# Attention values taken from the transposed keys, modulation reduced to gate rows, and the early schedule rearranged

A Trainium2 kernel in Tile, reviewed for correctness before it was run.

## The reference

~~~python
import numpy as np
import jax
import jax.numpy as jnp
def _softmax(x, axis=-1):
    return jax.nn.softmax(x, axis=axis)
def _gelu(x):
    return jax.nn.gelu(x, approximate=True)
def _silu(x):
    return jax.nn.silu(x)
def _sigmoid(x):
    return jax.nn.sigmoid(x)
def _layernorm(x, axis=-1, eps=1e-05):
    m = jnp.mean(x, axis=axis, keepdims=True)
    v = jnp.var(x, axis=axis, keepdims=True)
    return (x - m) / jnp.sqrt(v + eps)
def _scatter_add(tgt, idx, src, axis=0):
    return tgt.at[idx].add(src)
def _segment_sum(src, seg, n):
    return jax.ops.segment_sum(src, seg, n)
kernel_name = 'mk_adaln_d1_jaxref_r8_e8062f'
def setup_inputs(seed: int=0):
    np.random.seed(seed)
    _w = jnp.asarray
    def _L0_attn_setup():
        import jax, jax.numpy as jnp
        import numpy as np
        H = 16
        W = 32
        D_MODEL = 128
        D_FF = 512
        EPS = 1e-05
        def _layernorm(x, g, b):
            mu = jnp.mean(x, axis=-1, keepdims=True)
            var = jnp.mean(jnp.square(x - mu), axis=-1, keepdims=True)
            return (x - mu) * jax.lax.rsqrt(var + EPS) * g + b
        def _sliding_attn(q, k, v, w):
            B, Hh, S, d = q.shape
            nc = S // w
            qc = q.reshape(B, Hh, nc, w, d)
            kp = jnp.pad(k, ((0, 0), (0, 0), (w, w), (0, 0)))
            vp = jnp.pad(v, ((0, 0), (0, 0), (w, w), (0, 0)))
            idx = (jnp.arange(nc) * w)[:, None] + jnp.arange(3 * w)[None, :]
            kc = kp[:, :, idx, :]
            vc = vp[:, :, idx, :]
            scores = jnp.einsum('bhcqd,bhckd->bhcqk', qc, kc)
            q_pos = jnp.arange(nc)[:, None, None] * w + jnp.arange(w)[None, :, None]
            k_pos = jnp.arange(nc)[:, None, None] * w - w + jnp.arange(3 * w)[None, None, :]
            rel = k_pos - q_pos
            valid = (jnp.abs(rel) <= w) & (k_pos >= 0) & (k_pos < S)
            scores = jnp.where(valid[None, None], scores, jnp.float32(-1000000000.0))
            p = jax.nn.softmax(scores, axis=-1)
            out = jnp.einsum('bhcqk,bhckd->bhcqd', p, vc)
            return out.reshape(B, Hh, S, d)
        key = jax.random.key(seed)
        ks = jax.random.split(key, 8)
        B, S = (2, 512)
        src = jax.random.normal(ks[0], (B, S, D_MODEL), dtype=jnp.float32)
        ln1_g = jnp.ones((D_MODEL,), jnp.float32)
        ln1_b = jnp.zeros((D_MODEL,), jnp.float32)
        ln2_g = jnp.ones((D_MODEL,), jnp.float32)
        ln2_b = jnp.zeros((D_MODEL,), jnp.float32)
        W1 = jax.random.normal(ks[1], (D_MODEL, D_FF), jnp.float32) * 0.02
        b1 = jnp.zeros((D_FF,), jnp.float32)
        W2 = jax.random.normal(ks[2], (D_FF, D_MODEL), jnp.float32) * 0.02
        b2 = jnp.zeros((D_MODEL,), jnp.float32)
        return {'src': src, 'ln1_g': ln1_g, 'ln1_b': ln1_b, 'ln2_g': ln2_g, 'ln2_b': ln2_b, 'W1': W1, 'b1': b1, 'W2': W2, 'b2': b2}
    _L0_attn_in = _L0_attn_setup()
    def _L0_ffn_setup():
        import jax, jax.numpy as jnp
        import numpy as np
        TOP_K = 2
        def _ffn(x, w1, b1, w2, b2):
            h = jax.nn.gelu(x @ w1.T + b1, approximate=False)
            return h @ w2.T + b2
        key = jax.random.key(seed)
        ks = jax.random.split(key, 10)
        D, F, E = (128, 512, 8)
        s = 0.02
        return {'x': jax.random.normal(ks[0], (2, 512, D), dtype=jnp.float32), 'gate_w': jax.random.normal(ks[1], (E, D), dtype=jnp.float32) * s, 'w1': jax.random.normal(ks[2], (E, F, D), dtype=jnp.float32) * s, 'b1': jax.random.normal(ks[3], (E, F), dtype=jnp.float32) * s, 'w2': jax.random.normal(ks[4], (E, D, F), dtype=jnp.float32) * s, 'b2': jax.random.normal(ks[5], (E, D), dtype=jnp.float32) * s, 'sw1': jax.random.normal(ks[6], (F, D), dtype=jnp.float32) * s, 'sb1': jax.random.normal(ks[7], (F,), dtype=jnp.float32) * s, 'sw2': jax.random.normal(ks[8], (D, F), dtype=jnp.float32) * s, 'sb2': jax.random.normal(ks[9], (D,), dtype=jnp.float32) * s}
    _L0_ffn_in = _L0_ffn_setup()
    _L0_c = _w((lambda *s: np.random.randn(*s).astype(np.float32) * 0.05)(4, 128))
    _L0_wmod = _w((lambda *s: np.random.randn(*s).astype(np.float32) * 0.05)(128, 6 * 128) * 128 ** (-0.5))
    _d = {'L0_attn_src': _L0_attn_in['src'], 'L0_attn_ln1_g': _L0_attn_in['ln1_g'], 'L0_attn_ln1_b': _L0_attn_in['ln1_b'], 'L0_attn_ln2_g': _L0_attn_in['ln2_g'], 'L0_attn_ln2_b': _L0_attn_in['ln2_b'], 'L0_attn_W1': _L0_attn_in['W1'], 'L0_attn_b1': _L0_attn_in['b1'], 'L0_attn_W2': _L0_attn_in['W2'], 'L0_attn_b2': _L0_attn_in['b2'], 'L0_ffn_gate_w': _L0_ffn_in['gate_w'], 'L0_ffn_w1': _L0_ffn_in['w1'], 'L0_ffn_b1': _L0_ffn_in['b1'], 'L0_ffn_w2': _L0_ffn_in['w2'], 'L0_ffn_b2': _L0_ffn_in['b2'], 'L0_ffn_sw1': _L0_ffn_in['sw1'], 'L0_ffn_sb1': _L0_ffn_in['sb1'], 'L0_ffn_sw2': _L0_ffn_in['sw2'], 'L0_ffn_sb2': _L0_ffn_in['sb2'], 'L0_c': _L0_c, 'L0_wmod': _L0_wmod}
    _x0 = _d['L0_attn_src']
    _d['L0_attn_src'] = jax.random.normal(jax.random.fold_in(jax.random.key(seed), 1), (4, 1024, 128), dtype=_x0.dtype)
    del _x0
    return _d
def reference(L0_attn_src, L0_attn_ln1_g, L0_attn_ln1_b, L0_attn_ln2_g, L0_attn_ln2_b, L0_attn_W1, L0_attn_b1, L0_attn_W2, L0_attn_b2, L0_ffn_gate_w, L0_ffn_w1, L0_ffn_b1, L0_ffn_w2, L0_ffn_b2, L0_ffn_sw1, L0_ffn_sb1, L0_ffn_sw2, L0_ffn_sb2, L0_c, L0_wmod):
    def _L0_attn_ref(src, ln1_g, ln1_b, ln2_g, ln2_b, W1, b1, W2, b2):
        import jax, jax.numpy as jnp
        import numpy as np
        H = 16
        W = 32
        D_MODEL = 128
        D_FF = 512
        EPS = 1e-05
        def _layernorm(x, g, b):
            mu = jnp.mean(x, axis=-1, keepdims=True)
            var = jnp.mean(jnp.square(x - mu), axis=-1, keepdims=True)
            return (x - mu) * jax.lax.rsqrt(var + EPS) * g + b
        def _sliding_attn(q, k, v, w):
            B, Hh, S, d = q.shape
            nc = S // w
            qc = q.reshape(B, Hh, nc, w, d)
            kp = jnp.pad(k, ((0, 0), (0, 0), (w, w), (0, 0)))
            vp = jnp.pad(v, ((0, 0), (0, 0), (w, w), (0, 0)))
            idx = (jnp.arange(nc) * w)[:, None] + jnp.arange(3 * w)[None, :]
            kc = kp[:, :, idx, :]
            vc = vp[:, :, idx, :]
            scores = jnp.einsum('bhcqd,bhckd->bhcqk', qc, kc)
            q_pos = jnp.arange(nc)[:, None, None] * w + jnp.arange(w)[None, :, None]
            k_pos = jnp.arange(nc)[:, None, None] * w - w + jnp.arange(3 * w)[None, None, :]
            rel = k_pos - q_pos
            valid = (jnp.abs(rel) <= w) & (k_pos >= 0) & (k_pos < S)
            scores = jnp.where(valid[None, None], scores, jnp.float32(-1000000000.0))
            p = jax.nn.softmax(scores, axis=-1)
            out = jnp.einsum('bhcqk,bhckd->bhcqd', p, vc)
            return out.reshape(B, Hh, S, d)
        B, S, _ = src.shape
        d_head = D_MODEL // H
        qkv = src.reshape(B, S, H, d_head).transpose(0, 2, 1, 3)
        attn = _sliding_attn(qkv, qkv, qkv, W)
        attn = attn.transpose(0, 2, 1, 3).reshape(B, S, D_MODEL)
        x = _layernorm(src + attn, ln1_g, ln1_b)
        ff = jnp.maximum(x @ W1 + b1, 0.0) @ W2 + b2
        return _layernorm(x + ff, ln2_g, ln2_b)
    def _L0_ffn_ref(x, gate_w, w1, b1, w2, b2, sw1, sb1, sw2, sb2):
        import jax, jax.numpy as jnp
        import numpy as np
        TOP_K = 2
        def _ffn(x, w1, b1, w2, b2):
            h = jax.nn.gelu(x @ w1.T + b1, approximate=False)
            return h @ w2.T + b2
        B, S, D = x.shape
        E = gate_w.shape[0]
        xt = x.reshape(-1, D)
        scores = jax.nn.softmax(xt @ gate_w.T, axis=-1)
        topk_w, topk_idx = jax.lax.top_k(scores, TOP_K)
        out = jnp.zeros_like(xt)
        for e in range(E):
            we = jnp.sum(jnp.where(topk_idx == e, topk_w, 0.0), axis=-1)
            out = out + we[:, None] * _ffn(xt, w1[e], b1[e], w2[e], b2[e])
        out = out + _ffn(xt, sw1, sb1, sw2, sb2)
        return out.reshape(B, S, D)
    x = L0_attn_src
    mod = (_silu(L0_c) @ L0_wmod).reshape(L0_c.shape[0], 6, 1, -1)
    sa, ca, ga, sb, cb, gb = (mod[:, 0], mod[:, 1], mod[:, 2], mod[:, 3], mod[:, 4], mod[:, 5])
    ga = (2 * (ga >= 0) - 1) * jnp.maximum(jnp.abs(ga), 0.25)
    gb = (2 * (gb >= 0) - 1) * jnp.maximum(jnp.abs(gb), 0.25)
    h = _layernorm(x, axis=-1) * (1 + ca) + sa
    x = x + ga * _L0_attn_ref(h, L0_attn_ln1_g, L0_attn_ln1_b, L0_attn_ln2_g, L0_attn_ln2_b, L0_attn_W1, L0_attn_b1, L0_attn_W2, L0_attn_b2)
    h = _layernorm(x, axis=-1) * (1 + cb) + sb
    x = x + gb * _L0_ffn_ref(h, L0_ffn_gate_w, L0_ffn_w1, L0_ffn_b1, L0_ffn_w2, L0_ffn_b2, L0_ffn_sw1, L0_ffn_sb1, L0_ffn_sw2, L0_ffn_sb2)
    return x
_drawn_inputs = setup_inputs
def setup_inputs(seed=0):
    import zlib
    import numpy as np
    out = dict(_drawn_inputs(seed))
    spreads = {'L0_attn_ln1_g': (1.0, 0.2),
     'L0_attn_ln1_b': (0.0, 0.322),
     'L0_attn_ln2_g': (1.0, 0.2),
     'L0_attn_ln2_b': (0.0, 0.288),
     'L0_attn_b1': (0.0, 0.8),
     'L0_attn_b2': (0.0, 0.3)}
    factors = {'L0_attn_W1': 3.68,
     'L0_attn_W2': 2.909,
     'L0_ffn_gate_w': 8.0,
     'L0_ffn_w1': 8.0,
     'L0_ffn_b1': 8.0,
     'L0_ffn_w2': 8.0,
     'L0_ffn_b2': 22.552,
     'L0_ffn_sw1': 4.408,
     'L0_ffn_sb1': 8.0,
     'L0_ffn_sw2': 4.303,
     'L0_ffn_sb2': 8.0}
    for name, (base, spread) in spreads.items():
        noise = np.random.default_rng([zlib.crc32(name.encode()), seed]).standard_normal(out[name].shape)
        drawn = base * np.exp(spread * noise) if base else spread * noise
        out[name] = jnp.asarray(drawn.astype(out[name].dtype))
    for name, factor in factors.items():
        out[name] = (out[name] * factor).astype(out[name].dtype)
    return out
~~~

## The kernel before

This version passed the check below.

Parts that the change does not touch are left out, as marked.

~~~python
from contextlib import ExitStack
import concourse.bass as bass
import concourse.tile as tile
from concourse import mybir
from concourse._compat import with_exitstack
from concourse.masks import make_identity
F32 = mybir.dt.float32
BF16 = mybir.dt.bfloat16
I32 = mybir.dt.int32
AF = mybir.ActivationFunctionType
ALU = mybir.AluOpType
AX = mybir.AxisListType
P = 128
D = 128
B, S = 4, 1024
H, DH = 16, 8
W = 32
QT_N = 64
F = 512
NF = F // P
E = 8
BT = 4
GR = 256
NG = 2 * 4096 // GR + E - 1
LIST = 4096 + GR
ROWS = E * LIST + E * GR
WROW = F + NF * D + NF
TPB = S // P
NT = B * TPB
NBLK = NT // BT
EPS = 1e-5
MASKED = -1e9
# ... lines 33 to 51 left out
):
    nc = tc.nc
    cp = ctx.enter_context(tc.tile_pool(name="const", bufs=1))
    def const(name, shape, dtype=F32):
        return cp.tile(shape, dtype, tag=name, name=name)
    one = ctx.enter_context(tc.tile_pool(name="one", bufs=1))
    two = ctx.enter_context(tc.tile_pool(name="two", bufs=2))
    small = ctx.enter_context(tc.tile_pool(name="small", bufs=3))
# ... lines 60 to 68 left out
    wm = two.tile([P, 6 * D], F32, tag="ex", name="wm", bufs=3)
# ... lines 70 to 100 left out
    psb = ctx.enter_context(tc.tile_pool(name="psb", bufs=3, space=bass.MemoryType.PSUM))
    pss = ctx.enter_context(tc.tile_pool(name="pss", bufs=1, space=bass.MemoryType.PSUM))
    shared_bank = ctx.enter_context(tc.tile_pool(name="psq", bufs=1, space=bass.MemoryType.PSUM)).tile(
# ... lines 104 to 111 left out
    def bank(name, shape=None):
        return pss.tile(shape or [P, 512], F32, tag="bank", name=name)
    def bcast(v, n=BT):
        return v.unsqueeze(1).to_broadcast([P, n, D])
    sc = const("sc", [P, B])
# ... lines 117 to 129 left out
    nc.vector.tensor_reduce(
        blk, ident.rearrange("p (g j d) -> p j g d", j=4, d=DH), AX.XY, ALU.max
    )
    RQ = QT_N + 3 * H
    seed = const("seed", [RQ, 3, P], BF16)
    shifts = [const(f"shift{v}", [RQ, H, P], BF16) for v in range(3)]
    starts_of = (0, -W, -2 * W)
    def mask_rows(rows, v):
        for sign in (1, -1):
            nc.gpsimd.affine_select(
                out=rows, in_=rows, pattern=[[sign, P]], compare_op=ALU.is_ge,
                fill=MASKED, base=W + sign * starts_of[v], channel_multiplier=-sign,
            )
    def make_seed():
# ... lines 144 to 149 left out
        for v in (1, 0, 2):
            mask_rows(seed[0:QT_N, v, :], v)
    def spread_seed(v, copy):
        rows = seed[0:QT_N, v, :].unsqueeze(1).to_broadcast([QT_N, H, P])
        heads_rows = seed[QT_N:RQ, 0, 0:H].unsqueeze(2).to_broadcast([3 * H, H, P])
        copy(shifts[v][0:QT_N, :, :], rows)
        copy(shifts[v][QT_N:RQ, :, :], heads_rows)
    seed2 = const("seed2", [P, 3, P], BF16)[QT_N:P, :, :]
    def make_seed2():
        nc.gpsimd.memset(seed2, 0.0)
        for v in range(3):
            mask_rows(seed2[:, v, :], v)
    v9s = [const(f"v9{i}", [P, TPB, H, DH + 1]) for i in range(2)]
    we = const("we", [P, NT, E + 1])
    tri = const("tri", [P, E, E])
    npads = [const(f"npad{i}", [P, RQ], BF16) for i in range(2)]
    h2t = const("h2t", [P, NT * P])
    SETS = 8
# ... lines 168 to 173 left out
    blank = two.tile([P, SETS, D + 2], F32, tag="wg", name="blank", bufs=4)
    def make_lists():
# ... lines 176 to 181 left out
        nc.gpsimd.iota(
            list_of, pattern=[[LIST, E]], base=0, channel_multiplier=0,
            allow_small_or_imprecise_dtypes=True,
        )
        nc.gpsimd.iota(
            place_of, pattern=[[2 * BT * P, NBLK], [P, BT]], base=0, channel_multiplier=1,
            allow_small_or_imprecise_dtypes=True,
        )
    def clear_lists(e):
        nc.gpsimd.iota(
            blank[:, :, D + 1], pattern=[[1, SETS]], base=2 * NT * P + e * SETS * P,
            channel_multiplier=SETS, allow_small_or_imprecise_dtypes=True,
        )
        r0 = min(e, E) * LIST + max(e - E, 0) * SETS * P
# ... lines 196 to 203 left out
    make_seed2()
    spread_seed(1, nc.vector.tensor_copy)
    spread_seed(0, nc.scalar.copy)
    stats = {}
    def measure(src, tag):
        st = small.tile([P, BT, 6], F32, tag="st", name=f"st_{tag}")
        mv = small.tile([P, BT, 2], F32, tag="mv", name=f"mv_{tag}")
        rs = small.tile([P, BT], F32, tag="rs", name=f"rs_{tag}")
        for t in range(BT):
            nc.vector.bn_stats(st[:, t, :], src[:, t, :])
        for t in range(BT):
            nc.vector.bn_aggr(mv[:, t, :], st[:, t, :])
        nc.gpsimd.tensor_scalar(rs, mv[:, :, 1], EPS, None, ALU.add)
        nc.gpsimd.tensor_tensor(rs, rs, nhalf, ALU.pow)
        stats[tag] = mv, rs
    def apply(dst, src, tag):
        mv, rs = stats.pop(tag)
        for t in range(BT):
            nc.vector.tensor_scalar(
                dst[:, t, :], src[:, t, :], mv[:, t, 0:1], rs[:, t : t + 1], ALU.subtract, ALU.mult
            )
    def wide_bank(name):
        return psb.tile([P, 2, 512], F32, tag="big", name=name)[:, 0, :]
    def turned(dst, src, scale, shift, name, space=bank):
        pt = space(name)
        for t in range(BT):
            nc.tensor.transpose(pt[:, t * P : (t + 1) * P], src[:, t, :], ident)
        nc.scalar.activation(dst, pt, AF.Identity, bias=shift, scale=scale)
    modt = const("modt", [P, 4, B])
    mod = const("mod", [P, B, 5, D])
    early = one.tile([P, NF * BT * P], F32, tag="hf", name="early")[0:B, :]
    raw = early[:, 0 : 6 * D].rearrange("b (a d) -> b a d", d=D)
    rows = early[:, 6 * D : 11 * D].rearrange("b (a d) -> b a d", d=D)
    pick = early[:, 11 * D : 15 * D].rearrange("b (a d) -> b a d", d=D)
    signs = one.tile([P, BT * P], F32, tag="x1t", name="signs")[0:B, :]
    signs = signs.rearrange("b (s a d) -> b s a d", s=2, d=D)
    def modulation_columns():
        pm = bank("pmt")
        for k, a in enumerate((0, 1, 3, 4)):
            nc.tensor.matmul(
                pm[:, k * B : (k + 1) * B], lhsT=wm[:, a * D : (a + 1) * D], rhs=sc,
                start=True, stop=True,
            )
        pm = pm[:, 0 : 4 * B].rearrange("p (k b) -> p k b", b=B)
        nc.vector.tensor_copy(modt, pm)
        for k in (1, 3):
            nc.vector.tensor_scalar(modt[:, k, :], modt[:, k, :], 1.0, None, ALU.add)
    def modulation_rows():
        for half in range(2):
            pm = bank(f"pmr{half}")[0:B, 0 : 3 * D]
            nc.tensor.matmul(
                pm, lhsT=sc, rhs=wm[:, half * 3 * D : (half + 1) * 3 * D], start=True, stop=True
            )
            nc.scalar.copy(raw[:, 3 * half : 3 * half + 3, :].rearrange("b a d -> b (a d)"), pm)
        g = raw.rearrange("b (h a) d -> b h a d", a=3)[:, :, 2, :]
        pos, neg = signs[:, 0, :, :], signs[:, 1, :, :]
        nc.vector.tensor_scalar(pos, g, 0.0, None, ALU.is_ge)
        nc.vector.tensor_scalar(neg, g, 0.0, None, ALU.is_lt)
        nc.vector.scalar_tensor_tensor(pos, g, 0.25, pos, ALU.max, ALU.mult)
        nc.vector.scalar_tensor_tensor(neg, g, -0.25, neg, ALU.min, ALU.mult)
        nc.vector.tensor_tensor(pos, pos, neg, ALU.add)
        nc.vector.tensor_scalar(rows[:, 0, :], raw[:, 1, :], 1.0, None, ALU.add)
        nc.vector.tensor_copy(rows[:, 1, :], raw[:, 0, :])
        for k in range(2):
            nc.vector.tensor_tensor(rows[:, 2 + k, :], pos[:, 0, :], gb2[:, k, :], ALU.mult)
        nc.vector.tensor_copy(rows[:, 4, :], pos[:, 1, :])
        nc.vector.tensor_copy(pick, ident[0:B, 0:B].unsqueeze(2).to_broadcast([B, B, P]))
    def modulation_spread(b):
        for k0, n in ((0, 3), (3, 2)):
            pm = bank(f"pms{b}_{k0}")[:, 0 : n * D]
            nc.tensor.matmul(
                pm, lhsT=pick[:, b, :], rhs=rows[:, k0 : k0 + n, :].rearrange("b a d -> b (a d)"),
                start=True, stop=True,
            )
            nc.scalar.copy(mod[:, b, k0 : k0 + n, :].rearrange("p a d -> p (a d)"), pm)
    heads = {}
    normed = {}
    def half_of(b, half):
        t0 = b * TPB + half * BT
        return xr[:, t0 : t0 + BT, :]
    def measure_x(b, half):
        measure(half_of(b, half), f"a{b}_{half}")
    def apply_x(b, half):
        if (b, half) == (0, 1):
            n4 = two.tile([P, BT, D], F32, tag="y", name="n4_0_1")
        else:
            n4 = one.tile([P, BT, D], F32, tag="n4", name=f"n4_{b}_{half}")
        apply(n4, half_of(b, half), f"a{b}_{half}")
        normed[b, half] = n4
    def keys(b, half):
        if half == 0:
            heads[b] = (
                two.tile([P, S], F32, tag="kt", name=f"kt{b}"),
                two.tile([P, 4, S], F32, tag="ks", name=f"ks{b}"),
                two.tile([P, 2 * TPB - 2, H, DH + 1], F32, tag="win", name=f"win{b}"),
            )
        kt, ks, _ = heads[b]
        cols = slice(half * BT * P, (half + 1) * BT * P)
        turned(
            kt[:, cols], normed[b, half], modt[:, 1, b : b + 1], modt[:, 0, b : b + 1],
            f"pk{b}_{half}",
        )
    def spread_keys(b, half, j):
        kt, ks, _ = heads[b]
        cols = slice(half * BT * P, (half + 1) * BT * P)
        if j < 2:
            nc.vector.tensor_scalar(ks[:, j, cols], kt[:, cols], blk[:, j : j + 1], None, ALU.mult)
        else:
            nc.scalar.activation(ks[:, j, cols], kt[:, cols], AF.Copy, scale=blk[:, j : j + 1])
    def make_v(b, half):
        n4 = normed.pop((b, half))
        v9 = v9s[b % 2]
        split = lambda v: v.rearrange("p t (h d) -> p t h d", d=DH)
        nc.gpsimd.tensor_tensor(n4, n4, bcast(mod[:, b, 0, :]), ALU.mult)
        nc.gpsimd.tensor_tensor(
            v9[:, half * BT : (half + 1) * BT, :, 0:DH], split(n4), split(bcast(mod[:, b, 1, :])),
            ALU.add,
        )
        if half:
            wins = heads[b][2].rearrange("p (t i) h d -> p i t (h d)", i=2)
            vf = v9.rearrange("p t h d -> p t (h d)")
            n = TPB - 1
            nc.sync.dma_start(wins[0 : P - W, 0, :, :], vf[W:P, 0:n, :])
            nc.sync.dma_start(wins[P - W : P, 0, :, :], vf[0:W, 1:TPB, :])
            nc.sync.dma_start(wins[0:W, 1, :, :], vf[P - W : P, 0:n, :])
            nc.sync.dma_start(wins[W:P, 1, :, :], vf[0 : P - W, 1:TPB, :])
    def window(t, qi):
        return min(max(t * P + qi * QT_N - W, 0), S - P)
    def offset(t, qi):
        return (t * P + qi * QT_N - window(t, qi)) // W
    def variant(t):
        return 0 if t == 0 else 2 if t == TPB - 1 else 1
    nms, nqs, exps, pos = {}, {}, {}, {}
    def scores(i):
        b, t = divmod(i, TPB)
        kt, ks, _ = heads[b]
        nm = small.tile([P, H], F32, tag="nm", name=f"nm{i}")
        ps = [psb.tile([P, 2, 4, P], F32, tag="big", name=f"s_{i}_{gp}") for gp in range(2)]
        for g in range(4):
            half, both = g % 2, variant(t) == 1
            own = slice(QT_N * half, QT_N * (half + 1))
            for qi in range(1 if both else 2):
                rows = (seed2 if half else seed[0:QT_N, :, :])[:, offset(t, qi), :]
                out = slice(0, P) if both else slice(qi * QT_N, (qi + 1) * QT_N)
                nc.tensor.matmul(
                    ps[g // 2][out, g % 2, :, :],
                    lhsT=twice[own, out], rhs=rows.unsqueeze(1).to_broadcast([QT_N, 4, P]),
                    start=True, stop=False, skip_group_check=True,
                )
        for qi in range(2):
            q0, k0 = t * P + qi * QT_N, window(t, qi)
            for g in range(4):
                rows = slice(32 * g, 32 * (g + 1))
                nc.tensor.matmul(
                    ps[g // 2][qi * QT_N : (qi + 1) * QT_N, g % 2, :, :],
                    lhsT=kt[rows, q0 : q0 + QT_N], rhs=ks[rows, :, k0 : k0 + P],
                    start=False, stop=True, skip_group_check=True,
                )
        for gp in range(2):
            nc.vector.tensor_reduce(
                nm[:, 8 * gp : 8 * gp + 8].rearrange("p (g j) -> p g j", g=2),
                ps[gp], AX.X, ALU.max, negate=True,
            )
        parts = npads[i % 2][:, QT_N:RQ].rearrange("p (s h) -> p s h", s=3)
        rest = small.tile([P, H], F32, tag="rest", name=f"rest{i}")
# ... lines 369 to 372 left out
    def maxima(i):
        pq = shared_bank[0:RQ, 320 + 64 * (i % 2) : 384 + 64 * (i % 2)].bitcast(BF16)
        nc.tensor.transpose(pq, npads[i % 2], identb)
        nqs[i] = two.tile([RQ, P], BF16, tag="nq", name=f"nq{i}")
        nc.scalar.copy(nqs[i], pq)
    def exponentials(i):
        b, t = divmod(i, TPB)
        kt, ks, _ = heads[b]
        nq = nqs.pop(i)
        ps = [psb.tile([P, 2, 4, 2, QT_N], F32, tag="big", name=f"st_{i}_{gp}") for gp in range(2)]
        for h in range(H):
            g, j = divmod(h, 4)
            if variant(t) == 1:
                nc.tensor.matmul(
                    ps[g // 2][:, g % 2, j, :, :].rearrange("p a q -> p (a q)"),
                    lhsT=shifts[1][:, h, :], rhs=nq,
                    start=j == 0, stop=False, skip_group_check=True,
                )
                continue
            for qi in range(2):
                which = offset(t, qi)
                nc.tensor.matmul(
                    ps[g // 2][:, g % 2, j, qi, :],
                    lhsT=shifts[which][:, h, :], rhs=nq[:, qi * QT_N : (qi + 1) * QT_N],
                    start=j == 0 and qi == 0, stop=False, skip_group_check=True,
                )
        for qi in range(2):
            q0, k0 = t * P + qi * QT_N, window(t, qi)
            for g in range(4):
                rows = slice(32 * g, 32 * (g + 1))
                nc.tensor.matmul(
                    ps[g // 2][:, g % 2, :, qi, :],
                    lhsT=kt[rows, k0 : k0 + P], rhs=ks[rows, :, q0 : q0 + QT_N],
                    start=False, stop=True, skip_group_check=True,
                )
        exps[i] = ps
    def evaluate(i, gp):
        ex = two.tile([P, 2, 4, 2, QT_N], F32, tag="ex", name=f"ex_{i}_{gp}", bufs=3)
# ... lines 411 to 413 left out
    def values(i, quarter):
        b, t = divmod(i, TPB)
        _, _, win = heads[b]
        v9 = v9s[b % 2]
        if quarter == 0:
            pos[i] = shared_bank[:, 160 * (i % 2) : 160 * (i % 2) + H * (DH + 1)].rearrange(
                "p (h d) -> p h d", d=DH + 1
            )
        o = pos[i]
        gp, g2 = divmod(quarter, 2)
        for j in range(4):
            h = 4 * quarter + j
            for qi in range(2):
                w = 2 * t + qi
                edge = w == 0 or w == 2 * TPB - 1
                v = v9[:, t, h, :] if edge else win[:, w - 1, h, :]
                nc.tensor.matmul(
                    o[qi * QT_N : (qi + 1) * QT_N, h, :],
                    lhsT=exps[i, gp][:, g2, j, qi, :], rhs=v,
                    start=True, stop=True, skip_group_check=True,
                )
        if quarter < 3:
            return
        if i % BT == 0:
            blocks[i // BT] = two.tile([P, BT, D], F32, tag="y", name=f"y{i // BT}")
        y = blocks[i // BT][:, i % BT, :].rearrange("p (h d) -> p h d", d=DH)
        rd = small.tile([P, H], F32, tag="rd", name=f"rd{i}")
        nc.vector.reciprocal(rd, o[:, :, DH])
        nc.vector.tensor_tensor(y, o[:, :, 0:DH], rd.unsqueeze(2).to_broadcast([P, H, DH]), ALU.mult)
        nc.gpsimd.tensor_tensor(y, y, v9[:, t, :, 0:DH], ALU.add)
    kept = {}
    def x_of(m):
        return xr[:, m * BT : (m + 1) * BT, :]
    def mod_of(m, k):
        return mod[:, m * BT // TPB, k, :]
    def measure_y(m):
        measure(blocks[m], f"b{m}")
    def apply_y(m):
        x1 = two.tile([P, BT, D], F32, tag="x1", name=f"x1_{m}")
        apply(x1, blocks.pop(m), f"b{m}")
        kept[m] = (x1,)
    def turn(m, space=bank):
        (x1,) = kept[m]
        x1t = one.tile([P, BT * P], F32, tag="x1t", name=f"x1t_{m}")
        turned(x1t, x1, g1t, b1t, f"px1_{m}", space)
        nc.gpsimd.tensor_tensor(x1, x1, bcast(g1), ALU.mult)
        nc.gpsimd.tensor_tensor(x1, x1, bcast(b1f), ALU.add)
        nc.gpsimd.tensor_tensor(x_of(m), x_of(m), bcast(mod_of(m, 3)), ALU.add)
        hf = one.tile([P, NF, BT * P], F32, tag="hf", name=f"hf_{m}")
        kept[m] = x1, x1t, hf
    def widen(m, c):
        x1, x1t, hf = kept[m]
        pf = bank(f"pf{m}_{c}")
        nc.tensor.matmul(pf, lhsT=f1[:, c * P : (c + 1) * P], rhs=x1t, start=True, stop=True)
        nc.scalar.activation(hf[:, c, :], pf, AF.Relu, bias=fb1[:, c : c + 1])
    def widen_pair(m, c0):
        _, x1t, hf = kept[m]
        pf = psb.tile([P, 2, BT * P], F32, tag="big", name=f"pf{m}_{c0}")
        for c in range(2):
            w = f1[:, (c0 + c) * P : (c0 + c + 1) * P]
            nc.tensor.matmul(pf[:, c, :], lhsT=w, rhs=x1t, start=True, stop=True)
        for c in range(2):
            bias = fb1[:, c0 + c : c0 + c + 1]
            nc.scalar.activation(hf[:, c0 + c, :], pf[:, c, :], AF.Relu, bias=bias)
    def narrow(m):
        x1, _, hf = kept[m]
        pg = bank(f"pg{m}", [P, BT, D])
        for t in range(BT):
            for c in range(NF):
                nc.tensor.matmul(
                    pg[:, t, :], lhsT=hf[:, c, t * P : (t + 1) * P], rhs=f2[:, c, :],
                    start=c == 0, stop=c == NF - 1,
                )
        kept[m] = x1, pg
    def add_ff(m):
        x1, pg = kept[m]
        nc.vector.tensor_tensor(x1, x1, pg, ALU.add)
    def measure_ff(m):
        measure(kept[m][0], f"c{m}")
    def apply_ff(m):
        x1, _ = kept[m]
        apply(x1, x1, f"c{m}")
        nc.gpsimd.tensor_tensor(x1, x1, bcast(mod_of(m, 2)), ALU.mult)
    def add_x(m):
        nc.vector.tensor_tensor(x_of(m), x_of(m), kept[m][0], ALU.add)
        measure(x_of(m), f"d{m}")
    def apply_x2(m):
        apply(kept[m][0], x_of(m), f"d{m}")
    def turn_again(m, space=bank):
        x1, _ = kept.pop(m)
        b = m * BT // TPB
        turned(
            h2t[:, m * BT * P : (m + 1) * BT * P], x1, modt[:, 3, b : b + 1], modt[:, 2, b : b + 1],
            f"ph{m}", space,
        )
    routing = {}
    def corner(name):
        return shared_bank
    def score_experts(m, space=bank):
        lg = space(f"pl{m}")[:, 0 : BT * E].rearrange("p (t e) -> p t e", e=E)
        for t in range(BT):
            cols = slice((m * BT + t) * P, (m * BT + t + 1) * P)
            nc.tensor.matmul(lg[:, t, :], lhsT=h2t[:, cols], rhs=gate, start=True, stop=True)
        routing[m] = lg
    def start_route(m):
        lg = routing[m]
        mx = small.tile([P, BT], F32, tag="mx", name=f"mx{m}")
        nc.vector.tensor_reduce(mx, lg, AX.X, ALU.max, negate=True)
        pr = small.tile([P, BT, E], F32, tag="pr", name=f"pr{m}")
        nc.vector.tensor_tensor(pr, lg, mx.unsqueeze(2).to_broadcast([P, BT, E]), ALU.add)
        routing[m] = pr
    def route_exp(m):
        nc.scalar.activation(routing[m], routing[m], AF.Exp)
    def route(m):
        pr = routing[m]
        sm = small.tile([P, BT], F32, tag="sm", name=f"sm{m}")
        nc.vector.tensor_reduce(sm, pr, AX.X, ALU.add)
        nc.vector.reciprocal(sm, sm)
        nc.vector.tensor_tensor(pr, pr, sm.unsqueeze(2).to_broadcast([P, BT, E]), ALU.mult)
        four = [P, BT, E, E]
        other, own = pr.unsqueeze(2).to_broadcast(four), pr.unsqueeze(3).to_broadcast(four)
        gt = small.tile(four, BF16, tag="gt", name=f"gt{m}", bufs=1)
        eq = small.tile(four, BF16, tag="eq", name=f"eq{m}", bufs=1)
        nc.vector.tensor_tensor(gt, other, own, ALU.is_gt)
        nc.vector.tensor_tensor(eq, other, own, ALU.is_equal)
        nc.vector.tensor_tensor(eq, eq, tri.unsqueeze(1).to_broadcast(four), ALU.mult)
        nc.vector.tensor_tensor(gt, gt, eq, ALU.add)
        rk = small.tile([P, BT, E], F32, tag="rk", name=f"rk{m}")
        nc.vector.tensor_reduce(rk, gt, AX.X, ALU.add)
        nc.vector.scalar_tensor_tensor(
            we[:, m * BT : (m + 1) * BT, 0:E], rk, 2.0, pr, ALU.is_lt, ALU.mult
        )
        mine = small.tile([P, BT, E], BF16, tag="mine", name=f"mine{m}", bufs=2)
        nc.vector.tensor_scalar(mine, rk, 2.0, None, ALU.is_lt)
        upto = small.tile([P, BT + 1, E], BF16, tag="upto", name=f"upto{m}", bufs=2)
        if m == 0:
# ... lines 550 to 552 left out
        for t in range(BT):
            nc.vector.tensor_tensor(upto[:, t + 1, :], upto[:, t, :], mine[:, t, :], ALU.add)
        counted[m] = upto
        routing[m] = rk, pr, mine
    counted, listed = {}, {}
    def turn_back(m, space=bank):
        pt = space(f"pb{m}")
        for t in range(BT):
            cols = slice((m * BT + t) * P, (m * BT + t + 1) * P)
            nc.tensor.transpose(pt[:, t * P : (t + 1) * P], h2t[:, cols], ident)
        pt = pt.rearrange("p (t d) -> p t d", d=D)
        rows2 = [
            two.tile([P, BT, D + 2], F32, tag=f"row{k}", name=f"row{m}_{k}") for k in range(2)
        ]
        for k in range(2):
            nc.scalar.copy(rows2[k][:, :, 0:D], pt)
        listed[m] = rows2
    def count(m, space=bank):
        _, _, mine = routing[m]
        pc = space(f"pc{m}")[:, 0 : BT * E]
        flat = lambda v: v.rearrange("p t e -> p (t e)")
        nc.tensor.matmul(pc, lhsT=tri_p, rhs=flat(mine), start=True, stop=False)
        nc.tensor.matmul(pc, lhsT=ones_p, rhs=flat(counted[m][:, 0:BT, :]), start=False, stop=True)
        routing[m] = (*routing[m], pc.rearrange("p (t e) -> p t e", e=E))
    def locate(m):
        rk, pr, _, pc = routing[m]
        at_row = small.tile([P, BT, E], F32, tag="at_row", name=f"at_row{m}")
        nc.vector.tensor_tensor(
            at_row, pc, list_of.unsqueeze(1).to_broadcast([P, BT, E]), ALU.add
        )
        routing[m] = rk, pr, at_row
    def address(m):
        rk, pr, at_row = routing.pop(m)
        rowf = small.tile([P, 2, BT], F32, tag="rowf", name=f"rowf{m}")
        for k in range(2):
            row = listed[m][k]
            for v, dst in ((at_row, rowf[:, k, :]), (pr, row[:, :, D])):
                own = small.tile([P, BT, E], F32, tag="own", name=f"own{m}_{k}")
                nc.vector.scalar_tensor_tensor(own, rk, float(k), v, ALU.is_equal, ALU.mult)
                nc.vector.tensor_reduce(dst, own, AX.X, ALU.add)
            nc.vector.tensor_scalar(
                row[:, :, D + 1], place_of[:, m * BT : (m + 1) * BT], float(k * BT * P), None,
                ALU.add,
            )
        listed[m] = listed[m], rowf
# ... lines 598 to 601 left out
    def send(m, t):
        rows2, rowf = listed[m]
        for k in range(2):
            rowi = small.tile([P, 1], I32, tag="rowi", name=f"rowi{m}_{t}_{k}")
# ... lines 606 to 612 left out
    def start_map():
        big = two.tile([P, 2016], F32, tag="win", name="map")
# ... lines 615 to 622 left out
    def make_map():
# ... lines 624 to 659 left out
        nc.vector.tensor_tensor(
            own, own, origin.unsqueeze(1).to_broadcast([P, NG, E + 1]), ALU.mult
        )
        begin = big[:, 968 : 968 + 2 * NG].rearrange("p (k g) -> p k g", k=2)
        nc.vector.tensor_reduce(begin[:, 0, :], own, AX.X, ALU.add)
        nc.vector.scalar_tensor_tensor(
            begin[:, 0, :], number, float(GR), begin[:, 0, :], ALU.mult, ALU.add
        )
        nc.vector.tensor_scalar(
            begin[:, 1, :], whose, float(E - 1), float(P), ALU.min, ALU.mult
        )
        nc.vector.tensor_copy(begins, begin)
    begins = const("begins", [P, 2, NG], I32)
    fetched = {}
    def fetch(g):
        row = nc.sync.value_load(begins[0:1, 0, g : g + 1], min_val=0, max_val=ROWS - GR)
        whose = nc.sync.value_load(begins[0:1, 1, g : g + 1], min_val=0, max_val=(E - 1) * P)
        xg = two.tile([P, GR // P, D + 2], F32, tag="xg", name=f"xg{g}", bufs=6)
# ... lines 678 to 680 left out
        if g == 0:
            for inst in sent:
                tc.add_manual_dep(
                    get.ins, inst.name,
                    mybir.DependencyInfo(mybir.DependencyClass.Sync, mybir.DependencyReason.DATA),
                    reason="all rows of the lists are there",
                )
        wg = two.tile([P, WROW], F32, tag="wg", name=f"wg{g}", bufs=4)
# ... lines 689 to 691 left out
    def turn_rows(g):
        xg, _ = fetched[g]
        pt = shared_bank[:, 0:GR]
        for j in range(GR // P):
            nc.tensor.transpose(pt[:, j * P : (j + 1) * P], xg[:, j, 0:D], ident)
        xt = two.tile([P, GR], F32, tag="xt", name=f"xt{g}")
        nc.scalar.copy(xt, pt)
        turned_rows[g] = xt
    def group_up(g):
        _, wg = fetched[g]
        xt = turned_rows.pop(g)
        hg = two.tile([P, NF, GR], F32, tag="ks", name=f"hg{g}")
        ph = psb.tile([P, NF, GR], F32, tag="big", name=f"ph{g}")
        for c in range(NF):
            nc.tensor.matmul(
                ph[:, c, :], lhsT=wg[:, c * P : (c + 1) * P], rhs=xt, start=True, stop=True
            )
        for c in range(NF):
# ... lines 710 to 713 left out
    def group_down(g):
        xg, wg = fetched.pop(g)
        hg = hidden.pop(g)
        py = bank(f"pyg{g}", [P, GR // P, D])
        for j in range(GR // P):
            for c in range(NF):
                nc.tensor.matmul(
                    py[:, j, :], lhsT=hg[:, c, j * P : (j + 1) * P],
                    rhs=wg[:, F + c * D : F + (c + 1) * D], start=c == 0, stop=c == NF - 1,
                )
        yg = two.tile([P, GR // P, D], F32, tag="yg", name=f"yg{g}", bufs=3)
        for j in range(GR // P):
            nc.vector.tensor_scalar(yg[:, j, :], py[:, j, :], xg[:, j, D : D + 1], None, ALU.mult)
        for j in range(GR // P):
            to = small.tile([P, 1], I32, tag="to", name=f"to{g}_{j}")
            nc.gpsimd.tensor_copy(to, xg[:, j, D + 1 : D + 2])
            go_out = nc.gpsimd.indirect_dma_start(
                out=results, out_offset=bass.IndirectOffsetOnAxis(ap=to, axis=0),
                in_=yg[:, j, :], in_offset=None,
            )
            alone(go_out.ins, "results", "a result has a place of its own, or one nobody reads")
            arrived.append(go_out.ins)
    read_back = {}
    def read(m):
        if m % 4 == 0:
            read_back[m // 4] = two.tile([P, 4, 2, BT, D], F32, tag="ks", name=f"back{m}")
# ... lines 740 to 743 left out
        )
        if m == 0:
            for inst in arrived:
                tc.add_manual_dep(
                    get.ins, inst.name,
                    mybir.DependencyInfo(mybir.DependencyClass.Sync, mybir.DependencyReason.DATA),
                    reason="all results are there",
                )
    def combine(m):
        b = m * BT // TPB
        y0, y1 = (read_back[m // 4][:, m % 4, k, :, :] for k in range(2))
        nc.vector.tensor_tensor(y0, y0, y1, ALU.add)
        nc.gpsimd.tensor_tensor(y0, y0, bcast(mod[:, b, 4, :]), ALU.mult)
        if m:
            finish(m - 1)
    def finish(m):
        b, half = divmod(m, TPB // BT)
        xs = x_of(m)
        nc.vector.tensor_tensor(xs, xs, read_back[m // 4][:, m % 4, 0, :, :], ALU.add)
        nc.sync.dma_start(out_v[b][:, half * BT : (half + 1) * BT, :], xs)
    def up(m):
        hg = two.tile([P, NF, BT * P], F32, tag="ks", name=f"hs{m}")
        for c0 in range(0, NF, 2):
            ph = psb.tile([P, 2, BT * P], F32, tag="big", name=f"phs{m}_{c0}")
            for c in range(c0, c0 + 2):
                nc.tensor.matmul(
                    ph[:, c - c0, :], lhsT=ws[:, c * P : (c + 1) * P],
                    rhs=h2t[:, m * BT * P : (m + 1) * BT * P], start=True, stop=True,
                )
            for c in range(c0, c0 + 2):
# ... lines 774 to 779 left out
    def weigh(m):
        pw = shared_bank[0 : E + 1, :]
        for t in range(BT):
            nc.tensor.transpose(pw[:, t * P : (t + 1) * P], we[:, m * BT + t, :], ident)
        if m % 2 == 0:
            weights[m // 2] = two.tile([E + 1, 2, BT * P], F32, tag="kt", name=f"wt{m}")
        nc.vector.tensor_copy(weights[m // 2][:, m % 2, :], pw)
    def down(m):
        hg = hidden.pop((m, "shared"))
        wt = weights[m // 2][:, m % 2, :]
        py = bank(f"py{m}", [P, BT, D])
        for t in range(BT):
            nc.tensor.matmul(
                py[:, t, :], lhsT=wt[:, t * P : (t + 1) * P], rhs=b2e, start=t == 0, stop=False,
                skip_group_check=True,
            )
        for t in range(BT):
            for c in range(NF):
                nc.tensor.matmul(
                    py[:, t, :], lhsT=hg[:, c, t * P : (t + 1) * P],
                    rhs=ws[:, F + c * D : F + (c + 1) * D],
                    start=False, stop=c == NF - 1, skip_group_check=True,
                )
        weights[m, "sum"] = py
    def settle(m):
        py = weights.pop((m, "sum"))
        acc = two.tile([P, BT, D], F32, tag="y", name=f"acc{m}")
        nc.vector.tensor_tensor(acc, py, bcast(mod_of(m, 4)), ALU.mult)
        nc.vector.tensor_tensor(x_of(m), x_of(m), acc, ALU.add)
    places = {}
    def at(i, place, f, *args):
        places.setdefault((i, place), []).append(lambda: f(*args))
    at(0, "b", modulation_rows)
    at(0, "A", apply_x, 0, 1)
    at(0, "d", modulation_spread, 0)
    at(0, "B", make_v, 0, 0)
    at(1, "b", keys, 0, 1)
    for j in range(4):
        at(1, "B", spread_keys, 0, 1, j)
    at(1, "B", make_v, 0, 1)
    for b in range(1, B):
        at(b + 1, "a", modulation_spread, b)
    for b in range(1, B):
        i = (b - 1) * TPB
        for half in range(2):
            at(i + 1 + 4 * half, "A", measure_x, b, half)
            at(i + 1 + 4 * half, "B", apply_x, b, half)
            at(i + 2 + 4 * half, "a", keys, b, half)
            for j in range(4):
                at(i + 2 + 4 * half, "B", spread_keys, b, half, j)
            at(i + 3 + 4 * half, "B", make_v, b, half)
    for m in range(NBLK):
        q = m * BT
        at(q + 7, "B", measure_y, m)
        at(q + 8, "A", apply_y, m)
        at(q + 8, "b", turn, m)
        at(q + 8, "d", widen, m, 0)
        at(q + 9, "b", widen, m, 1)
        at(q + 9, "d", widen, m, 2)
        at(q + 10, "b", widen, m, 3)
        at(q + 10, "d", narrow, m)
        at(q + 11, "A", add_ff, m)
        at(q + 11, "B", measure_ff, m)
        at(q + 12, "B", apply_ff, m)
        at(q + 13, "B", add_x, m)
        at(q + 14, "A", apply_x2, m)
        at(q + 15, "b", turn_again, m)
# ... lines 847 to 862 left out
    for j in range(4):
        spread_keys(0, 0, j)
    measure_x(0, 1)
    for i in range(2):
        for q in range(2):
            own = slice(q * QT_N, (q + 1) * QT_N)
            nc.vector.tensor_copy(npads[i][own, 0:QT_N], identb[own, own])
    for v9 in v9s:
        nc.gpsimd.memset(v9[:, :, :, DH : DH + 1], 1.0)
    nc.gpsimd.memset(we[:, :, E : E + 1], 1.0)
    nc.gpsimd.tensor_tensor(b1f, b1f, fb2, ALU.add)
    nc.gpsimd.memset(tri, 1.0)
    nc.gpsimd.affine_select(
        out=tri, in_=tri, pattern=[[1, E], [-1, E]], compare_op=ALU.is_gt,
        fill=0.0, base=0, channel_multiplier=0,
    )
    at(1, "B", spread_seed, 2, nc.scalar.copy)
    make_lists()
    for i in range(NT + 3):
        def go(place):
            for f in places.pop((i, place), ()):
                f()
        now, before = 0 <= i - 3 < NT, 0 <= i - 2 < NT
        go("A")
        if i < NT:
            scores(i)
        if 0 <= i - 1 < NT:
            maxima(i - 1)
        go("b")
# ... lines 892 to 923 left out
    measure_ff(6)
    measure_y(7)
    turn_again(5, wide_bank)
    up(0)
    send(4, 0)
    weigh(1)
    apply_y(7)
    apply_ff(6)
    choose(5)
# ... lines 933 to 1009 left out
def kernel(**inputs):
# ... lines 1011 to 1038 left out
    for name, v in given.items():
        v = np.ascontiguousarray(v)
        arrays[f"in_{name}"] = v
        args.append(
            nc.dram_tensor(f"in_{name}", v.shape, mybir.dt.from_np(v.dtype), kind="ExternalInput").ap()
        )
    args.append(nc.dram_tensor("out_0", (B, S, D), F32, kind="ExternalOutput").ap())
# ... lines 1046 to 1050 left out
~~~

## The change

The change stops computing the modulated layernorm twice. `make_v` now transposes the finished `kt` columns back through the PE and copies them into `v9`, so the broadcast rows of scale and shift are no longer needed. `mod` shrinks from five rows per batch to three, and the gate arithmetic moves off the start into `modulation_gates`. Early steps and the `measure_y`/`apply_y` pair get new places in the software pipeline so that the first scores start sooner.

~~~diff
--- before.py
+++ after.py
@@ -229,13 +229,13 @@
         for t in range(BT):
             nc.tensor.transpose(pt[:, t * P : (t + 1) * P], src[:, t, :], ident)
         nc.scalar.activation(dst, pt, AF.Identity, bias=shift, scale=scale)
     modt = const("modt", [P, 4, B])
-    mod = const("mod", [P, B, 5, D])
+    mod = const("mod", [P, B, 3, D])
     early = one.tile([P, NF * BT * P], F32, tag="hf", name="early")[0:B, :]
-    raw = early[:, 0 : 6 * D].rearrange("b (a d) -> b a d", d=D)
-    rows = early[:, 6 * D : 11 * D].rearrange("b (a d) -> b a d", d=D)
-    pick = early[:, 11 * D : 15 * D].rearrange("b (a d) -> b a d", d=D)
+    raw = early[:, 0 : 2 * D].rearrange("b (a d) -> b a d", d=D)
+    rows = early[:, 2 * D : 5 * D].rearrange("b (a d) -> b a d", d=D)
+    pick = early[:, 5 * D : 9 * D].rearrange("b (a d) -> b a d", d=D)
     signs = one.tile([P, BT * P], F32, tag="x1t", name="signs")[0:B, :]
     signs = signs.rearrange("b (s a d) -> b s a d", s=2, d=D)
     def modulation_columns():
         pm = bank("pmt")
@@ -248,35 +248,33 @@
         nc.vector.tensor_copy(modt, pm)
         for k in (1, 3):
             nc.vector.tensor_scalar(modt[:, k, :], modt[:, k, :], 1.0, None, ALU.add)
     def modulation_rows():
-        for half in range(2):
-            pm = bank(f"pmr{half}")[0:B, 0 : 3 * D]
+        pm = bank("pmr")[0:B, 0 : 2 * D]
+        for k, a in enumerate((2, 5)):
             nc.tensor.matmul(
-                pm, lhsT=sc, rhs=wm[:, half * 3 * D : (half + 1) * 3 * D], start=True, stop=True
-            )
-            nc.scalar.copy(raw[:, 3 * half : 3 * half + 3, :].rearrange("b a d -> b (a d)"), pm)
-        g = raw.rearrange("b (h a) d -> b h a d", a=3)[:, :, 2, :]
+                pm[:, k * D : (k + 1) * D], lhsT=sc, rhs=wm[:, a * D : (a + 1) * D],
+                start=True, stop=True,
+            )
+        nc.scalar.copy(raw.rearrange("b a d -> b (a d)"), pm)
+    def modulation_gates():
+        g = raw
         pos, neg = signs[:, 0, :, :], signs[:, 1, :, :]
         nc.vector.tensor_scalar(pos, g, 0.0, None, ALU.is_ge)
         nc.vector.tensor_scalar(neg, g, 0.0, None, ALU.is_lt)
         nc.vector.scalar_tensor_tensor(pos, g, 0.25, pos, ALU.max, ALU.mult)
         nc.vector.scalar_tensor_tensor(neg, g, -0.25, neg, ALU.min, ALU.mult)
         nc.vector.tensor_tensor(pos, pos, neg, ALU.add)
-        nc.vector.tensor_scalar(rows[:, 0, :], raw[:, 1, :], 1.0, None, ALU.add)
-        nc.vector.tensor_copy(rows[:, 1, :], raw[:, 0, :])
         for k in range(2):
-            nc.vector.tensor_tensor(rows[:, 2 + k, :], pos[:, 0, :], gb2[:, k, :], ALU.mult)
-        nc.vector.tensor_copy(rows[:, 4, :], pos[:, 1, :])
+            nc.vector.tensor_tensor(rows[:, k, :], pos[:, 0, :], gb2[:, k, :], ALU.mult)
+        nc.vector.tensor_copy(rows[:, 2, :], pos[:, 1, :])
         nc.vector.tensor_copy(pick, ident[0:B, 0:B].unsqueeze(2).to_broadcast([B, B, P]))
     def modulation_spread(b):
-        for k0, n in ((0, 3), (3, 2)):
-            pm = bank(f"pms{b}_{k0}")[:, 0 : n * D]
-            nc.tensor.matmul(
-                pm, lhsT=pick[:, b, :], rhs=rows[:, k0 : k0 + n, :].rearrange("b a d -> b (a d)"),
-                start=True, stop=True,
-            )
-            nc.scalar.copy(mod[:, b, k0 : k0 + n, :].rearrange("p a d -> p (a d)"), pm)
+        pm = bank(f"pms{b}")[:, 0 : 3 * D]
+        nc.tensor.matmul(
+            pm, lhsT=pick[:, b, :], rhs=rows.rearrange("b a d -> b (a d)"), start=True, stop=True
+        )
+        nc.scalar.copy(mod[:, b, :, :].rearrange("p a d -> p (a d)"), pm)
     heads = {}
     normed = {}
     def half_of(b, half):
         t0 = b * TPB + half * BT
@@ -299,9 +297,9 @@
             )
         kt, ks, _ = heads[b]
         cols = slice(half * BT * P, (half + 1) * BT * P)
         turned(
-            kt[:, cols], normed[b, half], modt[:, 1, b : b + 1], modt[:, 0, b : b + 1],
+            kt[:, cols], normed.pop((b, half)), modt[:, 1, b : b + 1], modt[:, 0, b : b + 1],
             f"pk{b}_{half}",
         )
     def spread_keys(b, half, j):
         kt, ks, _ = heads[b]
@@ -310,15 +308,17 @@
             nc.vector.tensor_scalar(ks[:, j, cols], kt[:, cols], blk[:, j : j + 1], None, ALU.mult)
         else:
             nc.scalar.activation(ks[:, j, cols], kt[:, cols], AF.Copy, scale=blk[:, j : j + 1])
     def make_v(b, half):
-        n4 = normed.pop((b, half))
         v9 = v9s[b % 2]
-        split = lambda v: v.rearrange("p t (h d) -> p t h d", d=DH)
-        nc.gpsimd.tensor_tensor(n4, n4, bcast(mod[:, b, 0, :]), ALU.mult)
-        nc.gpsimd.tensor_tensor(
-            v9[:, half * BT : (half + 1) * BT, :, 0:DH], split(n4), split(bcast(mod[:, b, 1, :])),
-            ALU.add,
+        kt = heads[b][0]
+        pt = bank(f"pv{b}_{half}")
+        for t in range(BT):
+            cols = slice((half * BT + t) * P, (half * BT + t + 1) * P)
+            nc.tensor.transpose(pt[:, t * P : (t + 1) * P], kt[:, cols], ident)
+        nc.scalar.copy(
+            v9[:, half * BT : (half + 1) * BT, :, 0:DH],
+            pt.rearrange("p (t h d) -> p t h d", h=H, d=DH),
         )
         if half:
             wins = heads[b][2].rearrange("p (t i) h d -> p i t (h d)", i=2)
             vf = v9.rearrange("p t h d -> p t (h d)")
@@ -457,9 +457,9 @@
         x1t = one.tile([P, BT * P], F32, tag="x1t", name=f"x1t_{m}")
         turned(x1t, x1, g1t, b1t, f"px1_{m}", space)
         nc.gpsimd.tensor_tensor(x1, x1, bcast(g1), ALU.mult)
         nc.gpsimd.tensor_tensor(x1, x1, bcast(b1f), ALU.add)
-        nc.gpsimd.tensor_tensor(x_of(m), x_of(m), bcast(mod_of(m, 3)), ALU.add)
+        nc.gpsimd.tensor_tensor(x_of(m), x_of(m), bcast(mod_of(m, 1)), ALU.add)
         hf = one.tile([P, NF, BT * P], F32, tag="hf", name=f"hf_{m}")
         kept[m] = x1, x1t, hf
     def widen(m, c):
         x1, x1t, hf = kept[m]
@@ -492,9 +492,9 @@
         measure(kept[m][0], f"c{m}")
     def apply_ff(m):
         x1, _ = kept[m]
         apply(x1, x1, f"c{m}")
-        nc.gpsimd.tensor_tensor(x1, x1, bcast(mod_of(m, 2)), ALU.mult)
+        nc.gpsimd.tensor_tensor(x1, x1, bcast(mod_of(m, 0)), ALU.mult)
     def add_x(m):
         nc.vector.tensor_tensor(x_of(m), x_of(m), kept[m][0], ALU.add)
         measure(x_of(m), f"d{m}")
     def apply_x2(m):
@@ -752,9 +752,9 @@
     def combine(m):
         b = m * BT // TPB
         y0, y1 = (read_back[m // 4][:, m % 4, k, :, :] for k in range(2))
         nc.vector.tensor_tensor(y0, y0, y1, ALU.add)
-        nc.gpsimd.tensor_tensor(y0, y0, bcast(mod[:, b, 4, :]), ALU.mult)
+        nc.gpsimd.tensor_tensor(y0, y0, bcast(mod[:, b, 2, :]), ALU.mult)
         if m:
             finish(m - 1)
     def finish(m):
         b, half = divmod(m, TPB // BT)
@@ -803,36 +803,37 @@
         weights[m, "sum"] = py
     def settle(m):
         py = weights.pop((m, "sum"))
         acc = two.tile([P, BT, D], F32, tag="y", name=f"acc{m}")
-        nc.vector.tensor_tensor(acc, py, bcast(mod_of(m, 4)), ALU.mult)
+        nc.vector.tensor_tensor(acc, py, bcast(mod_of(m, 2)), ALU.mult)
         nc.vector.tensor_tensor(x_of(m), x_of(m), acc, ALU.add)
     places = {}
     def at(i, place, f, *args):
         places.setdefault((i, place), []).append(lambda: f(*args))
-    at(0, "b", modulation_rows)
     at(0, "A", apply_x, 0, 1)
-    at(0, "d", modulation_spread, 0)
-    at(0, "B", make_v, 0, 0)
+    at(0, "B", spread_seed, 2, nc.scalar.copy)
     at(1, "b", keys, 0, 1)
     for j in range(4):
-        at(1, "B", spread_keys, 0, 1, j)
-    at(1, "B", make_v, 0, 1)
-    for b in range(1, B):
-        at(b + 1, "a", modulation_spread, b)
+        at(1, "A", spread_keys, 0, 1, j)
+    at(1, "a", make_v, 0, 0)
+    at(2, "b", make_v, 0, 1)
+    at(3, "b", modulation_rows)
+    at(3, "B", modulation_gates)
+    for b in range(B):
+        at(b + 4, "a", modulation_spread, b)
     for b in range(1, B):
         i = (b - 1) * TPB
         for half in range(2):
             at(i + 1 + 4 * half, "A", measure_x, b, half)
             at(i + 1 + 4 * half, "B", apply_x, b, half)
             at(i + 2 + 4 * half, "a", keys, b, half)
             for j in range(4):
                 at(i + 2 + 4 * half, "B", spread_keys, b, half, j)
-            at(i + 3 + 4 * half, "B", make_v, b, half)
+            at(i + 3 + 4 * half, "a", make_v, b, half)
     for m in range(NBLK):
         q = m * BT
-        at(q + 7, "B", measure_y, m)
-        at(q + 8, "A", apply_y, m)
+        at(q + 7, "A", measure_y, m)
+        at(q + 7, "B", apply_y, m)
         at(q + 8, "b", turn, m)
         at(q + 8, "d", widen, m, 0)
         at(q + 9, "b", widen, m, 1)
         at(q + 9, "d", widen, m, 2)
@@ -875,9 +876,8 @@
     nc.gpsimd.affine_select(
         out=tri, in_=tri, pattern=[[1, E], [-1, E]], compare_op=ALU.is_gt,
         fill=0.0, base=0, channel_multiplier=0,
     )
-    at(1, "B", spread_seed, 2, nc.scalar.copy)
     make_lists()
     for i in range(NT + 3):
         def go(place):
             for f in places.pop((i, place), ()):
~~~

## The check

The check is the build for the chip, then a run in the instruction-level simulator with its race detector on. The run must end, and the outputs must be finite and agree with the reference within bounds. The ways it can end:

A. it passes
B. a data race: two accesses to the same memory (SBUF, PSUM or DRAM) that nothing orders, a PSUM bank conflict among them
C. a semaphore race: a wait that different increments can meet, or an increment or clear that is not ordered with a wait and can change what the wait sees
D. deadlock or hang: instructions wait on each other for ever, whether the build finds the cycle, the simulator stops, or the run times out
E. NaN or inf turns up in an output or on the way
F. wrong values: finite, but they differ from the reference by more than the check allows
G. a read of memory that was never written or still holds another tile's data, or an access out of bounds
H. the build refuses the kernel: no space, an operand or instruction that the hardware rules do not allow, or a check of the builder such as low-precision accumulation
I. the chip stops the program with an error

## The review, before the run

**Order of places (least trusted).** The visible loop body runs `go("A")`, then `scores(i)`, `maxima(i - 1)`, then `go("b")`. `go` pops the whole list for a place, so every "A" entry of a trip runs before any "b" entry of that trip.

The new schedule has `at(1, "b", keys, 0, 1)` together with `at(1, "A", spread_keys, 0, 1, j)`. The old place for `spread_keys` was (1, "B"), which is after "b".

In trip 1, all four `spread_keys(0, 1, j)` are therefore emitted before `keys(0, 1)`. They read `kt[:, 512:1024]` of `kt0`. The only earlier write to `kt0` is `keys(0, 0)`, which covers columns 0 to 511. `heads[0]` exists, so Python raises nothing.

Tile orders accesses as the code emits them. It sees a read with no earlier writer, then a later write, and makes the write wait for the read. No semaphore can repair this.

`kt0` is the first visible tile of tag "kt", so those bytes should be unwritten NaN. `ks0[:, j, 512:1024]` is filled from them and never refilled. The first matmul to use them is in `scores(3)`: for qi=1 the window is 3*128+64-32 = 416 to 543. NaN would spread from there to the outputs, if the read itself is not reported first.

**Other places in the new schedule.**
- For b ≥ 1, `keys` is at (i+2+4h, "a"), `spread_keys` at "B" of that trip and `make_v` at (i+3+4h, "a"). This order is sound.
- `make_v(0,1)` at (2, "b") follows `keys(0,1)` and precedes `values(0)` in trip 3.
- `make_v(2,0)` rewrites `v9s[0]` in trip 11, after `values(7)` in trip 10.
- `measure_y` at (q+7, "A") follows `values(4m+3)` in trip q+6.
- `x1_{m+2}` is first written at (q+15, "B"), after `turn_again(m)` at (q+15, "b"). Two slots suffice.

**Slots.**
- `wm` holds one of three "ex" slots until `modulation_rows` at (3, "b"). `ex_0_0` and `ex_0_1` take the other two in trip 2 or later. `ex_1_0` cannot come before trip 3, after "b". The fit is exact.
- `early` (tag "hf") is last read by `modulation_spread(3)` at (7, "a"). `hf_0` is first written at (8, "d").
- `signs` (tag "x1t") is finished in trip 3. `x1t_0` is first written in trip 8.
- The single "bank" slot is written and evacuated inside `make_v`, `modulation_rows` and `modulation_spread`. `narrow` holds it from (q+10, "d") to (q+11, "A"). The old `keys` at (10, "a") shows that "a" precedes "d".
- The new "a" users in trips 15, 19 and 23 meet routing places that are not shown. A `score_experts` result held across "a" would deadlock; this remains a small risk.

**Indices and layout.**
- `raw` holds chunks 2 and 5, which are ga and gb. `rows` holds ga·g2, ga·b2 and gb.
- The consumers moved from 2, 3, 4 to 0, 1, 2 in `apply_ff`, `turn`, `settle` and `combine`. No old index is left in the visible code.
- `early` uses 9D = 1152 of 2048 columns. The spread output is 384 fp32 columns and fits one bank.
- Transposing `kt` back gives tokens on partitions and (h d) along the row, which matches the copy into `v9`.

**PSUM bits.** `modulation_rows` issues two `start=True` matmuls to disjoint columns of one bank. The Trainium skill's PSUM page says a starting matmul clears bits and not data, and neither group accumulates afterwards. `modulation_columns` already did the same.

**Numerics.** `kt` is fp32 and the transpose is fp32. The values match the old expression up to rounding.

**Outcome.** The read of unwritten `kt0` columns is certain from the quoted lines. The open question is whether it is reported as an unwritten read or as the NaN it yields.

Chances: A 3%, B 1%, C 1%, D 5%, E 28%, F 3%, G 56%, H 2%, I 1%.

Forecast: G

## The result

The version read memory that it had not written, or went out of bounds.

~~~text
RuntimeError: Attempt to read data for sbuf tensor kt0_236 (id: 53) accessed memory that's uninitialized
~~~

## The repair

A later version passed the same check. Against the failing version:

~~~diff
--- before.py
+++ after.py
@@ -807,19 +807,19 @@
         nc.vector.tensor_tensor(acc, py, bcast(mod_of(m, 2)), ALU.mult)
         nc.vector.tensor_tensor(x_of(m), x_of(m), acc, ALU.add)
     places = {}
     def at(i, place, f, *args):
         places.setdefault((i, place), []).append(lambda: f(*args))
     at(0, "A", apply_x, 0, 1)
     at(0, "B", spread_seed, 2, nc.scalar.copy)
     at(1, "b", keys, 0, 1)
     for j in range(4):
-        at(1, "A", spread_keys, 0, 1, j)
+        at(1, "B", spread_keys, 0, 1, j)
     at(1, "a", make_v, 0, 0)
     at(2, "b", make_v, 0, 1)
     at(3, "b", modulation_rows)
     at(3, "B", modulation_gates)
     for b in range(B):
         at(b + 4, "a", modulation_spread, b)
     for b in range(1, B):
         i = (b - 1) * TPB
         for half in range(2):
~~~

## Why

The fault is one schedule line:

`at(1, "A", spread_keys, 0, 1, j)`

It stands beside `at(1, "b", keys, 0, 1)`. In the loop body `go("A")` comes first, then `scores(i)`, `maxima(i - 1)` and `go("b")`. `go` pops the list of one place and calls everything in it, so in trip 1 all four `spread_keys(0, 1, j)` are emitted before `keys(0, 1)`.

`keys(0, 1)` sets `cols = slice(half * BT * P, (half + 1) * BT * P)`. With half = 1 this is columns 512 to 1023, which it writes into `kt` through `turned`. `spread_keys(0, 1, j)` reads those same columns, as `kt[:, cols]`, into `ks[:, j, cols]`. The `half == 0` branch of `keys` allocates the three tiles of `heads[0]`, and that call writes only columns 0 to 511 of `kt`. The lookup in `heads` therefore succeeds, and the slice it reads has no writer yet.

Tile takes its dependencies from the order of emission. With no earlier write there is nothing for the read to wait on. The later write is ordered after the read, which is the wrong way round. The tool then reports that sbuf tensor `kt0_236` "accessed memory that's uninitialized".

The other visible readers of `kt0` do not fit the message:
- `spread_keys(0, 0, j)`, called before the loop, and `make_v(0, 0)` at (1, "a") read columns 0 to 511.
- `make_v(0, 1)` at (2, "b") comes a trip after `keys(0, 1)`.
- `scores(i)` reads `kt0` at its own 128 queries, so `scores(4)` is the first to go beyond column 511, three trips after the write.
- `exponentials(3)` reaches column 3*128 + 64 - 32 + 127 = 543, but it needs the output of `maxima(3)`, which runs in trip 4.

The repair changes only that line, back to `at(1, "B", spread_keys, 0, 1, j)`, the place it had before the change. The code that runs "B" is left out. That "B" follows "b" is supported by the earlier version, which had the same two places and passed, and by the repaired version, which passes. The repair is a cure: the read now has its writer in front of it, and `ks0` gets the real keys before `scores(3)` needs them. Nothing in the checker was relaxed.

The rest of the change stays as it was in the passing version, so it is not the cause. This covers the three-row `mod`, the renumbered indices, `make_v` by transpose, `modulation_gates`, the move of `spread_seed`, and the new places of `measure_y` and `apply_y`.

The message does not say which of the four calls raised it. Two of them (j < 2) are on the Vector engine and two on the Scalar engine.

## On a chip

By the code it would do harm: `spread_keys` would multiply whatever those bytes held, and nothing refills `ks0` columns 512 to 1023 in the code shown, so batch 0's scores from tile 3 on would be wrong. No check like the simulator's is shown to exist on the chip, and what the stale bytes would hold is not settled. This rests on the code alone and was not run on a chip.

## The review in hindsight

The review was right, in cause and in letter. The deciding step was to set `at(1, "A", spread_keys, 0, 1, j)` beside `at(1, "b", keys, 0, 1)` and then read the loop body for the order of the places: "every "A" entry of a trip runs before any "b" entry of that trip." It next asked who had written columns 512 to 1023 by then, and saw that `keys(0, 0)` covers only the lower half and that `heads[0]` exists, so Python would not object.

It also closed the tempting way out, that Tile would put the two in order, by noting that a read emitted first has no writer to wait for.

It left 28% on NaN. That hedge was about how the same read would be reported, not about the cause.

Some claims went further than the printed code. "The fit is exact" for the "ex" slots assumes the trip in which each `ex` tile is first written, and the calls to `evaluate` are in lines left out. The trips given for `values` rest on calls left out too. They did not bear on the forecast.

## What to carry to other kernels

When a step moves to another place in a hand-written software pipeline, list the places in the order in which the loop body runs them, and find the writer of each slice the step reads. Check the first batch apart from the steady pattern: here the entries for b ≥ 1 were sound, and the entry in the wrong order was one of those placed by hand for batch 0. Tile's automatic semaphores follow the order of emission, so they cannot mend a reader emitted before its writer. A tile that is half written passes every Python lookup, so the check has to be made by column range.
